# Zero-fill of the expert row table: two fills in flight on alternating semaphores, with the SP store/fill loops unrolled

A Trainium2 kernel in raw Bass, reviewed for correctness before it was run.

## The reference

~~~python
import numpy as np
import jax
import jax.numpy as jnp
def _softmax(x, axis=-1):
    return jax.nn.softmax(x, axis=axis)
def _gelu(x):
    return jax.nn.gelu(x, approximate=True)
def _silu(x):
    return jax.nn.silu(x)
def _sigmoid(x):
    return jax.nn.sigmoid(x)
def _layernorm(x, axis=-1, eps=1e-05):
    m = jnp.mean(x, axis=axis, keepdims=True)
    v = jnp.var(x, axis=axis, keepdims=True)
    return (x - m) / jnp.sqrt(v + eps)
def _scatter_add(tgt, idx, src, axis=0):
    return tgt.at[idx].add(src)
def _segment_sum(src, seg, n):
    return jax.ops.segment_sum(src, seg, n)
kernel_name = 'mk_lm_tower_d1_tok_ids512_r4_b3e938'
def setup_inputs(seed: int=0):
    np.random.seed(seed)
    _w = jnp.asarray
    def _rec_inputs():
        import jax
        import jax.numpy as jnp
        _rk = jax.random.key(seed)
        x = jax.random.randint(jax.random.fold_in(_rk, 1), (32, 96), 0, 31983, jnp.int32)
        return x
    x = _rec_inputs()
    def _L0_tok_setup():
        import jax, jax.numpy as jnp
        import numpy as np
        D_MODEL = 128
        D_FF = 512
        VOCAB = 8000
        B, N = (2, 96)
        EPS = 1e-06
        def positional_encoding(n, d):
            pos = np.arange(n)[:, None].astype(np.float64)
            i = np.arange(d)[None, :]
            ang = pos / np.power(10000.0, 2 * (i // 2) / np.float32(d))
            ang[:, 0::2] = np.sin(ang[:, 0::2])
            ang[:, 1::2] = np.cos(ang[:, 1::2])
            return jnp.asarray(ang, dtype=jnp.float32)
        def layer_norm(x, gamma, beta):
            mu = jnp.mean(x, axis=-1, keepdims=True)
            var = jnp.mean(jnp.square(x - mu), axis=-1, keepdims=True)
            return (x - mu) / jnp.sqrt(var + EPS) * gamma + beta
        key = jax.random.key(seed)
        ks = jax.random.split(key, 12)
        s = 0.02
        return {'tokens': jax.random.randint(ks[0], (B, N), 0, VOCAB, dtype=jnp.int32), 'emb': jax.random.normal(ks[1], (VOCAB, D_MODEL), jnp.float32) * s, 'Wq': jax.random.normal(ks[2], (D_MODEL, D_MODEL), jnp.float32) * s, 'bq': jnp.zeros((D_MODEL,), jnp.float32), 'Wk': jax.random.normal(ks[3], (D_MODEL, D_MODEL), jnp.float32) * s, 'bk': jnp.zeros((D_MODEL,), jnp.float32), 'Wv': jax.random.normal(ks[4], (D_MODEL, D_MODEL), jnp.float32) * s, 'bv': jnp.zeros((D_MODEL,), jnp.float32), 'attn_scale': jax.random.normal(ks[5], (D_MODEL,), jnp.float32) * 0.05, 'Wo': jax.random.normal(ks[6], (D_MODEL, D_MODEL), jnp.float32) * s, 'bo': jnp.zeros((D_MODEL,), jnp.float32), 'g1': jnp.ones((D_MODEL,), jnp.float32), 'beta1': jnp.zeros((D_MODEL,), jnp.float32), 'W1': jax.random.normal(ks[7], (D_MODEL, D_FF), jnp.float32) * s, 'bf1': jnp.zeros((D_FF,), jnp.float32), 'W2': jax.random.normal(ks[8], (D_FF, D_MODEL), jnp.float32) * s, 'bf2': jnp.zeros((D_MODEL,), jnp.float32), 'g2': jnp.ones((D_MODEL,), jnp.float32), 'beta2': jnp.zeros((D_MODEL,), jnp.float32)}
    _L0_tok_all = _L0_tok_setup()
    _L0_tok_in = {k: v for k, v in _L0_tok_all.items() if k in ('emb', 'Wq', 'bq', 'Wk', 'bk', 'Wv', 'bv', 'attn_scale', 'Wo', 'bo', 'g1', 'beta1', 'W1', 'bf1', 'W2', 'bf2', 'g2', 'beta2')}
    del _L0_tok_all
    def _L0_attn_setup():
        import jax, jax.numpy as jnp
        import numpy as np
        B, T, K, H = (8, 256, 128, 8)
        key = jax.random.key(seed)
        kx, kq, kk, kv, ko = jax.random.split(key, 5)
        s = 0.02
        return {'x': jax.random.normal(kx, (B, T, K), dtype=jnp.float32), 'Wq': jax.random.normal(kq, (K * H, K), dtype=jnp.float32) * s, 'Wk': jax.random.normal(kk, (K * H, K), dtype=jnp.float32) * s, 'Wv': jax.random.normal(kv, (K * H, K), dtype=jnp.float32) * s, 'Wo': jax.random.normal(ko, (K, K * H), dtype=jnp.float32) * s}
    _L0_attn_all = _L0_attn_setup()
    _L0_attn_in = {k: v for k, v in _L0_attn_all.items() if k in ('Wq', 'Wk', 'Wv', 'Wo')}
    del _L0_attn_all
    def _L0_ffn_setup():
        import jax, jax.numpy as jnp
        import numpy as np
        D, E, DR, K, DFF, DSH = (128, 64, 64, 2, 512, 256)
        TEMP = 0.7
        SHARED_SCALE = 0.25
        EPS = 1e-05
        def _ln(x, g, b):
            m = jnp.mean(x, axis=-1, keepdims=True)
            v = jnp.mean(jnp.square(x - m), axis=-1, keepdims=True)
            return (x - m) * jax.lax.rsqrt(v + EPS) * g + b
        key = jax.random.key(seed)
        ks = jax.random.split(key, 16)
        s = 0.02
        return {'x': jax.random.normal(ks[0], (1, 128, D), dtype=jnp.float32), 'ln1_g': jnp.ones((D,), jnp.float32), 'ln1_b': jnp.zeros((D,), jnp.float32), 'Wr': jax.random.normal(ks[1], (D, DR), jnp.float32) * s, 'codebook': jax.random.normal(ks[2], (E, DR), jnp.float32), 'W1': jax.random.normal(ks[3], (E, D, DFF), jnp.float32) * s, 'b1': jnp.zeros((E, DFF), jnp.float32), 'W2': jax.random.normal(ks[4], (E, DFF, D), jnp.float32) * s, 'b2': jnp.zeros((E, D), jnp.float32), 'Ws1': jax.random.normal(ks[5], (D, DSH), jnp.float32) * s, 'bs1': jnp.zeros((DSH,), jnp.float32), 'Ws2': jax.random.normal(ks[6], (DSH, D), jnp.float32) * s, 'bs2': jnp.zeros((D,), jnp.float32), 'ffln_g': jnp.ones((D,), jnp.float32), 'ffln_b': jnp.zeros((D,), jnp.float32), 'Wf1': jax.random.normal(ks[7], (D, DFF), jnp.float32) * s, 'bf1': jnp.zeros((DFF,), jnp.float32), 'Wf2': jax.random.normal(ks[8], (DFF, D), jnp.float32) * s, 'bf2': jnp.zeros((D,), jnp.float32)}
    _L0_ffn_all = _L0_ffn_setup()
    _L0_ffn_in = {k: v for k, v in _L0_ffn_all.items() if k in ('ln1_g', 'ln1_b', 'Wr', 'codebook', 'W1', 'b1', 'W2', 'b2', 'Ws1', 'bs1', 'Ws2', 'bs2', 'ffln_g', 'ffln_b', 'Wf1', 'bf1', 'Wf2', 'bf2')}
    del _L0_ffn_all
    return {'x': x, 'L0_tok_emb': _L0_tok_in['emb'], 'L0_tok_Wq': _L0_tok_in['Wq'], 'L0_tok_bq': _L0_tok_in['bq'], 'L0_tok_Wk': _L0_tok_in['Wk'], 'L0_tok_bk': _L0_tok_in['bk'], 'L0_tok_Wv': _L0_tok_in['Wv'], 'L0_tok_bv': _L0_tok_in['bv'], 'L0_tok_attn_scale': _L0_tok_in['attn_scale'], 'L0_tok_Wo': _L0_tok_in['Wo'], 'L0_tok_bo': _L0_tok_in['bo'], 'L0_tok_g1': _L0_tok_in['g1'], 'L0_tok_beta1': _L0_tok_in['beta1'], 'L0_tok_W1': _L0_tok_in['W1'], 'L0_tok_bf1': _L0_tok_in['bf1'], 'L0_tok_W2': _L0_tok_in['W2'], 'L0_tok_bf2': _L0_tok_in['bf2'], 'L0_tok_g2': _L0_tok_in['g2'], 'L0_tok_beta2': _L0_tok_in['beta2'], 'L0_attn_Wq': _L0_attn_in['Wq'], 'L0_attn_Wk': _L0_attn_in['Wk'], 'L0_attn_Wv': _L0_attn_in['Wv'], 'L0_attn_Wo': _L0_attn_in['Wo'], 'L0_ffn_ln1_g': _L0_ffn_in['ln1_g'], 'L0_ffn_ln1_b': _L0_ffn_in['ln1_b'], 'L0_ffn_Wr': _L0_ffn_in['Wr'], 'L0_ffn_codebook': _L0_ffn_in['codebook'], 'L0_ffn_W1': _L0_ffn_in['W1'], 'L0_ffn_b1': _L0_ffn_in['b1'], 'L0_ffn_W2': _L0_ffn_in['W2'], 'L0_ffn_b2': _L0_ffn_in['b2'], 'L0_ffn_Ws1': _L0_ffn_in['Ws1'], 'L0_ffn_bs1': _L0_ffn_in['bs1'], 'L0_ffn_Ws2': _L0_ffn_in['Ws2'], 'L0_ffn_bs2': _L0_ffn_in['bs2'], 'L0_ffn_ffln_g': _L0_ffn_in['ffln_g'], 'L0_ffn_ffln_b': _L0_ffn_in['ffln_b'], 'L0_ffn_Wf1': _L0_ffn_in['Wf1'], 'L0_ffn_bf1': _L0_ffn_in['bf1'], 'L0_ffn_Wf2': _L0_ffn_in['Wf2'], 'L0_ffn_bf2': _L0_ffn_in['bf2']}
def reference(x, L0_tok_emb, L0_tok_Wq, L0_tok_bq, L0_tok_Wk, L0_tok_bk, L0_tok_Wv, L0_tok_bv, L0_tok_attn_scale, L0_tok_Wo, L0_tok_bo, L0_tok_g1, L0_tok_beta1, L0_tok_W1, L0_tok_bf1, L0_tok_W2, L0_tok_bf2, L0_tok_g2, L0_tok_beta2, L0_attn_Wq, L0_attn_Wk, L0_attn_Wv, L0_attn_Wo, L0_ffn_ln1_g, L0_ffn_ln1_b, L0_ffn_Wr, L0_ffn_codebook, L0_ffn_W1, L0_ffn_b1, L0_ffn_W2, L0_ffn_b2, L0_ffn_Ws1, L0_ffn_bs1, L0_ffn_Ws2, L0_ffn_bs2, L0_ffn_ffln_g, L0_ffn_ffln_b, L0_ffn_Wf1, L0_ffn_bf1, L0_ffn_Wf2, L0_ffn_bf2):
    import jax
    import jax.numpy as jnp
    def _L0_tok_ref(tokens, emb, Wq, bq, Wk, bk, Wv, bv, attn_scale, Wo, bo, g1, beta1, W1, bf1, W2, bf2, g2, beta2):
        import jax, jax.numpy as jnp
        import numpy as np
        D_MODEL = 128
        D_FF = 512
        VOCAB = 8000
        B, N = (2, 96)
        EPS = 1e-06
        def positional_encoding(n, d):
            pos = np.arange(n)[:, None].astype(np.float64)
            i = np.arange(d)[None, :]
            ang = pos / np.power(10000.0, 2 * (i // 2) / np.float32(d))
            ang[:, 0::2] = np.sin(ang[:, 0::2])
            ang[:, 1::2] = np.cos(ang[:, 1::2])
            return jnp.asarray(ang, dtype=jnp.float32)
        def layer_norm(x, gamma, beta):
            mu = jnp.mean(x, axis=-1, keepdims=True)
            var = jnp.mean(jnp.square(x - mu), axis=-1, keepdims=True)
            return (x - mu) / jnp.sqrt(var + EPS) * gamma + beta
        x = emb[tokens] * jnp.sqrt(jnp.float32(D_MODEL))
        x = x + positional_encoding(N, D_MODEL)[None, :, :]
        q = x @ Wq + bq
        k = x @ Wk + bk
        v = x @ Wv + bv
        scores = jnp.einsum('d,bijd->bij', attn_scale, jnp.tanh(q[:, :, None, :] + k[:, None, :, :]))
        weights = jax.nn.softmax(scores, axis=-1)
        attn = jnp.einsum('bij,bjd->bid', weights, v)
        attn = attn @ Wo + bo
        x = layer_norm(x + attn, g1, beta1)
        h = jax.nn.relu(x @ W1 + bf1)
        y = h @ W2 + bf2
        return layer_norm(x + y, g2, beta2)
    def _L0_attn_ref(x, Wq, Wk, Wv, Wo):
        import jax, jax.numpy as jnp
        import numpy as np
        B, T, K, H = (8, 256, 128, 8)
        b, t, k = x.shape
        h = H
        scale = k ** 0.25
        def proj(W):
            return (x @ W.T).reshape(b, t, h, k).transpose(0, 2, 1, 3)
        q = proj(Wq) / scale
        kk_ = proj(Wk) / scale
        v = proj(Wv)
        dot = jnp.einsum('bhtd,bhsd->bhts', q, kk_)
        causal = jnp.tril(jnp.ones((t, t), dtype=bool))
        dot = jnp.where(causal[None, None], dot, -jnp.inf)
        attn = jax.nn.softmax(dot, axis=-1)
        out = jnp.einsum('bhts,bhsd->bhtd', attn, v)
        out = out.transpose(0, 2, 1, 3).reshape(b, t, h * k)
        return out @ Wo.T
    def _L0_ffn_ref(x, ln1_g, ln1_b, Wr, codebook, W1, b1, W2, b2, Ws1, bs1, Ws2, bs2, ffln_g, ffln_b, Wf1, bf1, Wf2, bf2):
        import jax, jax.numpy as jnp
        import numpy as np
        D, E, DR, K, DFF, DSH = (128, 64, 64, 2, 512, 256)
        TEMP = 0.7
        SHARED_SCALE = 0.25
        EPS = 1e-05
        def _ln(x, g, b):
            m = jnp.mean(x, axis=-1, keepdims=True)
            v = jnp.mean(jnp.square(x - m), axis=-1, keepdims=True)
            return (x - m) * jax.lax.rsqrt(v + EPS) * g + b
        B, S, _ = x.shape
        T = B * S
        h = _ln(x, ln1_g, ln1_b).reshape(T, D)
        r = h @ Wr
        logits = r @ codebook.T / TEMP
        probs = jax.nn.softmax(logits, axis=-1)
        vals, idx = jax.lax.top_k(probs, K)
        w = vals / jnp.sum(vals, axis=-1, keepdims=True)
        combine = jnp.zeros((T, E), x.dtype).at[jnp.arange(T)[:, None], idx].set(w)
        eh = jax.nn.silu(jnp.einsum('td,edf->tef', h, W1) + b1)
        eo = jnp.einsum('tef,efd->ted', eh, W2) + b2
        moe = jnp.einsum('te,ted->td', combine, eo)
        shared = (jax.nn.silu(h @ Ws1 + bs1) @ Ws2 + bs2) * SHARED_SCALE
        hmoe = (moe + shared).reshape(B, S, D)
        f = _ln(hmoe, ffln_g, ffln_b)
        f = jax.nn.silu(f @ Wf1 + bf1) @ Wf2 + bf2
        return x + hmoe + f
    h = _L0_tok_ref(x, L0_tok_emb, L0_tok_Wq, L0_tok_bq, L0_tok_Wk, L0_tok_bk, L0_tok_Wv, L0_tok_bv, L0_tok_attn_scale, L0_tok_Wo, L0_tok_bo, L0_tok_g1, L0_tok_beta1, L0_tok_W1, L0_tok_bf1, L0_tok_W2, L0_tok_bf2, L0_tok_g2, L0_tok_beta2)
    h = h + _L0_attn_ref(_layernorm(h, axis=-1), L0_attn_Wq, L0_attn_Wk, L0_attn_Wv, L0_attn_Wo)
    h = h + _L0_ffn_ref(_layernorm(h, axis=-1), L0_ffn_ln1_g, L0_ffn_ln1_b, L0_ffn_Wr, L0_ffn_codebook, L0_ffn_W1, L0_ffn_b1, L0_ffn_W2, L0_ffn_b2, L0_ffn_Ws1, L0_ffn_bs1, L0_ffn_Ws2, L0_ffn_bs2, L0_ffn_ffln_g, L0_ffn_ffln_b, L0_ffn_Wf1, L0_ffn_bf1, L0_ffn_Wf2, L0_ffn_bf2)
    return h
_drawn_inputs = setup_inputs
def setup_inputs(seed=0):
    import zlib
    import numpy as np
    out = dict(_drawn_inputs(seed))
    spreads = {'L0_tok_bq': (0.0, 2.0),
     'L0_tok_bk': (0.0, 2.0),
     'L0_tok_bv': (0.0, 0.1),
     'L0_tok_bo': (0.0, 0.1),
     'L0_tok_g1': (1.0, 0.2),
     'L0_tok_beta1': (0.0, 0.1),
     'L0_tok_bf1': (0.0, 0.293),
     'L0_tok_bf2': (0.0, 0.1),
     'L0_tok_g2': (1.0, 0.2),
     'L0_tok_beta2': (0.0, 0.1),
     'L0_ffn_ln1_g': (1.0, 0.557),
     'L0_ffn_ln1_b': (0.0, 0.561),
     'L0_ffn_b1': (0.0, 0.784),
     'L0_ffn_b2': (0.0, 0.1),
     'L0_ffn_bs1': (0.0, 0.8),
     'L0_ffn_bs2': (0.0, 0.609),
     'L0_ffn_ffln_g': (1.0, 0.6),
     'L0_ffn_ffln_b': (0.0, 2.0),
     'L0_ffn_bf1': (0.0, 0.662),
     'L0_ffn_bf2': (0.0, 0.1)}
    factors = {'L0_tok_Wq': 198.462,
     'L0_tok_Wk': 37.719,
     'L0_tok_attn_scale': 37.6,
     'L0_attn_Wq': 8.0,
     'L0_attn_Wk': 8.0,
     'L0_ffn_Ws1': 8.0,
     'L0_ffn_Ws2': 8.0}
    for name, (base, spread) in spreads.items():
        noise = np.random.default_rng([zlib.crc32(name.encode()), seed]).standard_normal(out[name].shape)
        drawn = base * np.exp(spread * noise) if base else spread * noise
        out[name] = jnp.asarray(drawn.astype(out[name].dtype))
    for name, factor in factors.items():
        out[name] = (out[name] * factor).astype(out[name].dtype)
    return out
~~~

## The kernel before

This version passed the check below.

Parts that the change does not touch are left out, as marked.

~~~python
from contextlib import ExitStack
import concourse.bass as bass
import numpy as np
from concourse import mybir
F32 = mybir.dt.float32
BF16 = mybir.dt.bfloat16
I32 = mybir.dt.int32
U32 = mybir.dt.uint32
ACT = mybir.ActivationFunctionType
ALU = mybir.AluOpType
AX = mybir.AxisListType
B, N, D = 32, 96, 128
G = 2
PAIRS = B // G
TN = G * N
T = B * N
VOCAB, DFF, H = 8000, 512, 8
FC = DFF // D
E, DR, TOPK, DSH = 64, 64, 2, 256
SC2 = DSH // D
TILE = 128
SLOTS = 16
ROWS_AHEAD = 8
BLOCK = 8
FIXED = 49
LEAST = 3
MOST = -(-((T * TOPK - E) // TILE + E - FIXED) // BLOCK)
MAXT = FIXED + MOST * BLOCK
RESULT_SEMS = 8
SINGLE = 4
ROWS4, TILES3 = 4, 3
NT = T // TILE
NB = NT // G
NBT = G * TILE
RELAY = BLOCK + 1
PAGES = E * T // TILE
FILLS = PAIRS
FILLS_AHEAD = 4
HALF = T // FILLS // 2
DC = D + 1
NO_ID = 8192
SHARED_LATE = 4
RESIDUALS = 3
ROWS_FIRST = 1
QG = 4
SPLIT = 2
QM = N // (QG * SPLIT)
CQ = 3
CPB = QM // CQ
CH = G * CPB
CW = SPLIT * QG * CQ * N
TRING = 4
EARLY = 2
VC = D + 2
EPS_TOK, EPS = 1e-6, 1e-5
SCALE = 1.0 / float(D) ** 0.5
TEMP = 0.7
SHARED = 0.25
MASKED = 2.0 ** 100
WCOLS = 2 * DFF + FC + D
ROWS = ["bo", "g2", "beta2", "bs2", "fbf2"]
FIRST, PAST = -1, PAIRS + 6
SHARED_EARLY = 3
BIG_ORDER = [
# ... lines 65 to 69 left out
T_ORDER = [
    (2, "p1_turn"), (5, "tn_turn"), (3, "xa_turn"), (0, "xs_turn"), (2, "x1_turn"),
]
YA_ORDER = [
# ... lines 74 to 96 left out
BIG_USE, T_USE, YA_USE = (numbered(order) for order in (BIG_ORDER, T_ORDER, YA_ORDER))
for j in range(SHARED_EARLY, NB - SHARED_LATE):
    BIG_USE[f"shared {j}", PAIRS - 1] = len(BIG_USE)
def program(nc, io, out):
    with ExitStack() as ctx:
        def sb(name, shape, dt=F32):
            return ctx.enter_context(nc.sbuf_tensor(name, shape, dt))
        def ps(name):
            return ctx.enter_context(nc.psum_tensor(name, [128, 512], F32))
        rows_dram = nc.dram_tensor("rows_dram", ((PAGES + 1) * TILE, DC), F32).ap()
        x_dram = nc.dram_tensor("x_dram", (T, D), F32).ap()
        eo_dram = nc.dram_tensor("eo_dram", (TOPK * T, D), F32).ap()
# ... lines 109 to 156 left out
        choice = sb("choice", [N, B * TOPK])
        res = sb("res", [128, PAIRS, G, D])
        xr = res[:, :, :, :].rearrange("p a g d -> p (a g d)")[:, 0:NT * D].rearrange("p (j n) -> p j n", j=NB)
        hall = sb("hall", [D, PAIRS, TN])
        gaps = sb("gaps", [N, PAIRS * G])
        gaps_t = sb("gaps_t", [128, NT])
        gap_e = sb("gap_e", [128, NT])
        base_e = sb("base_e", [128, NT])
        wts = sb("wts", [128, NT, TOPK])
        rows_now = sb("rows_now", [N, G * TOPK, DC])
        slots = sb("slots", [N, PAIRS * G * TOPK], I32)
        hm = sb("hm", [128, G, D])
        emb = sb("emb", [N, G, D])
# ... lines 170 to 191 left out
        pr_all = kept[:, 2 * H * D:].rearrange("p (a n) -> p a n", n=N)
        ysh = kept[:, 0:NT * D].rearrange("p (j n) -> p j n", j=NB)
        pr = pr_all[0:N, :, :]
        prT_all = sb("prT", [128, G * H * N])
        prT = prT_all[0:N, :].rearrange("p (a n) -> p a n", n=N)
        hrow = [prT_all[:, r * DC:(r + 1) * DC] for r in range(ROWS_AHEAD)]
        mx2 = sb("mx2", [N, G * H])
        es2 = sb("es2", [N, G * H])
# ... lines 200 to 203 left out
        topi = sb("topi", [N, G, 8], U32)
        topf = sb("topf", [N, PAIRS * G * TOPK])
        oh = sb("oh", [N, G, TOPK, E])
        ohs = sb("ohs", [N, G, E])
# ... lines 208 to 210 left out
        rank = sb("rank", [N, G * TOPK])
        slotf = sb("slotf", [N, PAIRS * G * TOPK])
        stat = {n: sb("stat_" + n, [N, G, 6]) for n in ("x1", "x2", "h0", "h1")}
        mv = {n: sb("mv_" + n, [N, G, 2]) for n in ("x1", "x2", "h0", "h1")}
# ... lines 215 to 226 left out
        ui = sb("ui", [MAXT, 1], I32)
        tinfo = sb("tinfo", [MAXT, 4])
        ttab = sb("ttab", [1, 2 * MAXT + 2], I32)
        toff = sb("toff", [TILE, ROWS_AHEAD], I32)
        hbT = sb("hbT", [D, 2, TILE])
        act_h = sb("act_h", [D, 2, DFF])
        zeros = act_h[:, :, :].rearrange("p a n -> p (a n)")
        ring = [arena[:, i * CW:(i + 1) * CW] for i in range(TRING)]
        er = arena[:, 0:NT * TOPK * D].rearrange("p (a j d) -> p a j d", a=NB, j=G * TOPK)
# ... lines 236 to 241 left out
        fn = gT_cols[:, 8 * D:10 * D].rearrange("p (g d) -> p g d", g=G)
        fstat = sb("fstat", [128, G, 6])
        fmv = sb("fmv", [128, G, 2])
        fve = sb("fve", [128, G])
        frstd = sb("frstd", [128, G])
        b_s, b_qk, b_o, b_t, b_y = ps("b_s"), ps("b_qk"), ps("b_o"), ps("b_t"), ps("b_y")
        big = [ps("big0"), ps("big1"), ps("big2")]
        p_score = b_s[:, 0:SPLIT * N].rearrange("p (s n) -> p s n", s=SPLIT)
        p_q = b_qk[:, 0:TN]
        p_k = b_qk[:, TN:2 * TN]
        p_vp = b_y[0:N, 0:G * D].rearrange("p (g n) -> p g n", g=G)
        p_rT = b_y[0:DR, 0:TN]
        p_lg = b_y[0:N, 288:288 + G * E].rearrange("p (g e) -> p g e", g=G)
        p_att = b_y[0:N, 0:G * VC].rearrange("p (g n) -> p g n", g=G)
        p_y = b_y[0:N, 0:G * D].rearrange("p (g n) -> p g n", g=G)
        p_ranks = b_y[0:N, 320:320 + G * E]
        p_rank = p_ranks.rearrange("p (g n) -> p g n", g=G)
        p_o = b_o[0:N, 0:G * D].rearrange("p (g n) -> p g n", g=G)
        s = {n: ctx.enter_context(nc.semaphore("s_" + n)) for n in [
            "ids", "ld_a", "ld_b", "late", "consts", "gate", "pool_c", "setup_mm", "setup",
            "raw_mm", "raw_ev", "emb0", "emb1", "emb2", "xs", "kept", "xs_t", "qk", "queries", "add", "tanh", "score",
            "nmax", "exp1", "p1t", "vp", "att", "x1h", "x1_t", "x1T", "f", "y2",
            "h0_rows", "xa", "xa_t", "hg", "hv", "s2", "rs2", "pn",
            "nmax2", "halved", "t2", "o_init", "att2", "res", "tn", "tn_t", "r", "lg",
            "hot", "ohs", "cum", "oh", "rank_ps", "slot", "tid", "scat", "gap_e", "chain",
            "big0_ev", "big1_ev", "big2_ev", "t_ev", "ya_ev",
            *[f"{m}_{n}" for m in ("var", "rstd") for n in ("x1", "x2", "h0", "h1")],
            "x_st", "relaid", "gaps_t", "ysh", "cnt", "tinfo", "trow", "ttab", "zeros", "filled", "x_back", "toff",
            *[f"w{i}" for i in range(SLOTS)], *[f"{n}{r}" for n in ("h", "st") for r in range(ROWS_AHEAD)],
            "tr", "hbT", "g1", "silu", "g2", "eo",
            *[f"er{i}" for i in range(RESULT_SEMS)], "sh_ps", "sh", "ys", "fve", "frstd", "fn", "fT_ps",
            "fT", "f1", "fa", "f2", "of", "out"]}
        s_w = [s[f"w{i}"] for i in range(SLOTS)]
        s_h, s_st = ([s[f"{n}{r}"] for r in range(ROWS_AHEAD)] for n in ("h", "st"))
        s_big = [s["big0_ev"], s["big1_ev"], s["big2_ev"]]
        block = ctx.enter_context(nc.Block())
        def gate(eng, sem, value):
            eng.wait_ge(sem, value)
            eng.sem_inc(s["gate"], 1)
        def bank(p, what):
            return big[BIG_USE[what, p] % 3]
        def bank_free(p, what):
            use = BIG_USE[what, p]
            return s_big[use % 3], use // 3
        def big_read(p, what):
            use = BIG_USE[what, p]
            return s_big[use % 3], use // 3 + 1
        def shared_bank(j):
            return bank(PAIRS - 1, f"shared {j}") if j < NB - SHARED_LATE else big[j % 2]
        def blocks_less(eng, n):
            at = MAXT + n
            return eng.value_load(ttab[0:1, at:at + 1], min_val=LEAST - n, max_val=MOST - n)
        def number(t):
            return t if known(t) else t[0] * BLOCK + (FIXED + t[1])
        def of_ring(t, size):
            return (t if known(t) else FIXED + t[1]) % size
        def uses(t, size):
            if known(t):
                return t // size + 1
            r = FIXED + t[1]
            return t[0] + len(range(r % size, FIXED, size)) + 1
        def later(t, n):
            return t + n if t + n < FIXED else (0, t + n - FIXED)
        def result_sem(j):
            return j if j < SINGLE else SINGLE + (j - SINGLE) // 2
        def next_tile(t):
            if known(t):
                return t + 1 if t + 1 < FIXED else (0, 0)
            return (t[0], t[1] + 1) if t[1] + 1 < BLOCK else (t[0] + 1, 0)
        def tile_less(t, n):
            if known(t):
                return t - n
            if t[1] >= n:
                return (t[0], t[1] - n)
            return (t[0] - 1, t[1] - n + BLOCK) if not known(t[0]) or t[0] > 0 else FIXED + t[1] - n
        def load_rows(eng, t):
            r = of_ring(t, ROWS_AHEAD)
            page = eng.value_load(ttab[0:1, bass.ds(number(t) + (MAXT + 2), 1)], min_val=0, max_val=PAGES)
            eng.dma_start(hrow[r], rows_dram.rearrange("(t p) c -> t p c", p=TILE)[bass.ds(page, 1), :, :]
                         .rearrange("a p c -> (a p) c")).then_inc(s_h[r], 16)
# ... lines 322 to 326 left out
        def _(sp):
            def load(dst, src, sem):
                sp.dma_start(dst, src).then_inc(sem, 16)
            load(tok_i[:, :], io["x"], s["ids"])
            load(ident[:, :], io["ident"], s["ld_a"])
            load(pe_rows[:, :], io["pe"], s["ld_a"])
            load(wqk[:, 0, :], io["L0_tok_Wq"], s["ld_a"])
            load(wqk[:, 1, :], io["L0_tok_Wk"], s["ld_a"])
            load(cols[:, :], io["cols"], s["ld_a"])
            sp.wait_ge(s["emb0"], 16 * G)
            load(wvT[:, :], io["tok_WvT"], s["ld_b"])
            load(wo[:, :], io["L0_tok_Wo"], s["ld_b"])
            for n in ROWS:
                load(rows[n][:, :], io["row_" + n].partition_broadcast(128), s["ld_b"])
            for i, n in enumerate(["Wq", "Wk", "Wv", "WoT"]):
                load(raw[:, i, :].rearrange("p (h d) -> p h d", h=H),
                     io["attn_" + n].rearrange("(h k) d -> k h d", h=H), s["late"])
            load(w1[:, :], io["L0_tok_W1"], s["late"])
            load(w2[:, :, :], io["L0_tok_W2"].rearrange("(c p) n -> p c n", p=D), s["late"])
            load(mask[:, :], io["mask"], s["late"])
            load(wr[:, :], io["L0_ffn_Wr"], s["late"])
            load(cbT[:, :], io["cbT"], s["late"])
            load(tri[:, :], io["tri"], s["late"])
            load(shift_eye[:, :], io["shift_eye"], s["late"])
            load(ws1[:, :], io["L0_ffn_Ws1"], s["late"])
            load(ws2[:, :, :], io["L0_ffn_Ws2"].rearrange("(c p) n -> p c n", p=D), s["late"])
            load(wf1[:, :], io["L0_ffn_Wf1"], s["late"])
            load(wf2[:, :, :], io["L0_ffn_Wf2"].rearrange("(c p) n -> p c n", p=D), s["late"])
            sp.wait_ge(s["zeros"], 1)
            def fill(f, before=None):
                if before is not None:
                    gate(sp, s["filled"], before)
                parts = rows_dram[0:PAGES * TILE, :].rearrange("(e q r) c -> q e (r c)", e=E, r=HALF)
                for h in range(2):
                    sp.dma_start(
                        parts[bass.ds(f * 2 + h, 1), :, :].rearrange("q e (a n) -> (q e) a n", a=FILLS),
                        zeros[h * E:(h + 1) * E, 0:HALF * DC // FILLS].unsqueeze(1)
                        .to_broadcast([E, FILLS, HALF * DC // FILLS])).then_inc(s["filled"], 16)
            def store_x(p):
                gate(sp, s["res"], p + 1)
                sp.dma_start(x_dram[bass.ds(p * TN, TN), :].rearrange("(g n) d -> n g d", g=G),
                             pair_of(res, p)).then_inc(s["x_st"], 16)
            sp.wait_ge(s["ya_ev"], YA_USE["attend1", 0] + 1)
            sp.dma_start(rows_dram[PAGES * TILE:, :], zeros[:, 0:DC]).then_inc(s["filled"], 16)
            for f in range(FILLS_AHEAD):
                fill(f, 32 * f + 16)
            store_x(0)
            with sp.Fori(1, FILLS - FILLS_AHEAD + 1) as p:
                store_x(p)
                fill(p + (FILLS_AHEAD - 1), 32 * (p + (FILLS_AHEAD - 1)) + 16)
            with sp.Fori(FILLS - FILLS_AHEAD + 1, PAIRS) as p:
                store_x(p)
            sp.wait_ge(s["ttab"], 1)
            def load_expert(t):
                slot = of_ring(t, SLOTS)
                e = sp.value_load(ttab[0:1, bass.ds(number(t), 1)], min_val=0, max_val=E - 1)
                sp.dma_start(wslot[:, slot, :], io["wpack"][bass.ds(e, 1), :, :]).then_inc(s_w[slot], 16)
            def next_expert(t):
                if known(t):
                    sp.wait_ge(s["eo"], t + 1)
                else:
                    gate(sp, s["eo"], number(t) + 1)
                load_expert(later(t, SLOTS) if known(t) else (t[0] + 1, t[1]))
            for t in range(ROWS_FIRST):
                load_expert(t)
            sp.wait_ge(s["scat"], 16 * TOPK * B)
            load_rows(sp, 0)
            for t in range(1, ROWS_AHEAD):
                load_rows(sp, t)
                load_expert(t + ROWS_FIRST - 1)
            for t in range(ROWS_AHEAD + ROWS_FIRST - 1, SLOTS):
                load_expert(t)
            for t in range(FIXED):
                if t == BLOCK:
                    sp.wait_ge(s["x_st"], 16 * PAIRS)
                    load(xr.rearrange("p j (g d) -> p (j g) d", g=G), x_dram.rearrange("(q r) d -> r q d", r=TILE),
                         s["x_back"])
                if t + SLOTS < FIXED + BLOCK:
                    next_expert(t)
            blocks = blocks_less(sp, 0)
            with sp.Fori(0, blocks - 1) as v:
                for r in range(BLOCK):
                    next_expert((v, r))
            for r in range(ROWS_AHEAD):
                gate(sp, s_st[of_ring((0, r), ROWS_AHEAD)], (blocks + (uses((0, r), ROWS_AHEAD) - 1)) * 16)
            def load_results(first, past):
                load(er[:, first:past, :, :].rearrange("p a (g k) d -> p (a g) (k d)", k=TOPK),
# ... lines 414 to 419 left out
            def store_out(p):
                gate(sp, s["of"], p + 1)
                sp.dma_start(out.rearrange("b n d -> (b n) d")[bass.ds(p * NBT, NBT), :]
                             .rearrange("(g r) d -> r g d", g=G), of[:, :, :]).then_inc(s["out"], 16)
            store_out(0)
            with sp.Fori(1, NB) as p:
                store_out(p)
            sp.wait_ge(s["out"], 16 * NB)
        @block.gpsimd
        def _(pool):
# ... lines 430 to 433 left out
            def gather_rows(dst, index, sem):
                pool.indirect_dma_start(
                    dst, None, io["L0_tok_emb"], bass.IndirectOffsetOnAxis(ap=index.bitcast(U32), axis=0),
                    bounds_check=VOCAB - 1, oob_is_err=False).then_inc(sem, 16)
            pool.wait_ge(s["ids"], 17)
            for p in range(EARLY):
                for g in range(G):
                    b = p * G + g
                    gather_rows(res[0:N, p, g, :], eidx[:, b:b + 1], s[f"emb{p}"])
            pool.memset(halves[:, 2 * G:], 0.5)
            pool.memset(base_e[:, :], float(np.exp(1.0 / TEMP)))
# ... lines 445 to 450 left out
            pool.iota(iota_t[:, :], [[1, 1]], base=0, channel_multiplier=1,
                      allow_small_or_imprecise_dtypes=True).then_inc(s["pool_c"], 1)
            pool.memset(zeros, 0.0).then_inc(s["zeros"], 1)
            def setup(p):
                if p:
# ... lines 456 to 459 left out
            def keep_x(p):
                if p == 0:
                    pool.wait_ge(s["setup"], 1)
                pool.wait_ge(s["xs"], p + 1)
                pool.tensor_tensor(pair_of(res, p), xs[:, :, :], v_bias[:, :].unsqueeze(1).to_broadcast([N, G, D]),
                                   ALU.add).then_inc(s["kept"], 1)
            def gather_emb(p, g):
                if p < EARLY:
                    return
                if g == 0:
                    wait(pool, s["xs"], p if p > EARLY else 0)
                b = p * G + g
                gather_rows(emb[:, g, :], eidx[:, b:b + 1], s["emb2"])
# ... lines 473 to 479 left out
            def normalise(p, k):
                pool.wait_ge(s["rs2"], 4 * p + k + 1)
                v = pr[:, 4 * k:4 * k + 4, :]
                pool.tensor_tensor(v, v, rs2[:, 4 * k:4 * k + 4].unsqueeze(2).to_broadcast([N, 4, N]),
                                   ALU.mult).then_inc(s["pn"], 1)
            def residual(p):
                pool.wait_ge(s["tn"], p + 1)
                for g in range(G):
                    last = pool.tensor_scalar(pair_of(res, p)[:, g, :], tn[:, g, :], grow[:, g:g + 1],
                                              mv["h1"][:, g, 0:1], ALU.mult, ALU.add)
                last.then_inc(s["res"], 1)
            def cum_pair(p):
                pool.wait_ge(s["rank_ps"], p + 1)
                pool.tensor_tensor(cums[:, 0, :], cums[:, 1, :], ohs[:, 1, :], ALU.add).then_inc(s["cum"], 1)
            def both_hot(p):
                wait(pool, s["cum"], p)
                pool.wait_ge(s["hot"], p + 1)
                pool.tensor_tensor(ohs[:, :, :], oh[:, :, 0, :], oh[:, :, 1, :], ALU.add).then_inc(s["ohs"], 1)
            def counted(p):
                pool.wait_ge(s["ohs"], p + 1)
                pool.tensor_tensor(cums[:, 1, :], cums[:, 0, :], ohs[:, 0, :], ALU.add).then_inc(s["oh"], 1)
            def keep_rows(p):
                wait(pool, s["scat"], p * 16 * G * TOPK)
                pool.wait_ge(s["tn"], p + 1)
                pool.tensor_copy(rows_now[:, :, 0:D].rearrange("p (g k) d -> p g k d", g=G),
                                 tn[:, :, :].unsqueeze(2).to_broadcast([N, G, TOPK, D]))
                pool.tensor_copy(rows_now[:, :, D], of_pair(choice, p)).then_inc(s["tid"], 1)
            def scatter_rows(p, g):
                if g == 0:
                    pool.wait_ge(s["tid"], p + 1)
                    pool.wait_ge(s["filled"], 32 * p + 48)
                    pool.wait_ge(s["slot"], p + 1)
                for k in range(TOPK):
                    j = g * TOPK + k
                    at_col = p * G * TOPK + j
                    pool.indirect_dma_start(
                        rows_dram, bass.IndirectOffsetOnAxis(ap=slots[:, at_col:at_col + 1].bitcast(U32), axis=0),
                        rows_now[:, j, :], None, bounds_check=E * T - 1,
                        oob_is_err=False).then_inc(s["scat"], 16)
            def body(n):
                at(n, 0, keep_x)
                at(n, -1, gather_emb, 0)
                at(n, 4, normalise, 3)
                at(n, 2, root, "x1")
                at(n, 5, both_hot)
                at(n, 5, counted)
                at(n, -1, gather_emb, 1)
                at(n, 5, keep_rows)
                at(n, 3, normalise, 0)
                at(n, 4, roots_h1)
                at(n, 5, scatter_rows, 0)
                at(n, 5, cum_pair)
                at(n, 4, residual)
                at(n, 2, setup)
                at(n, 2, root, "x2")
                at(n, 3, normalise, 1)
                at(n, 2, root, "h0")
                at(n, 3, normalise, 2)
                at(n, 5, scatter_rows, 1)
            in_turns(body)
            def store_rows(t):
                if known(t):
                    pool.wait_ge(s["eo"], t + 1)
                else:
                    gate(pool, s["eo"], number(t) + 1)
                r = of_ring(t, ROWS_AHEAD)
                pool.indirect_dma_start(
                    eo_dram, bass.IndirectOffsetOnAxis(ap=toff[:, r:r + 1].bitcast(U32), axis=0),
                    eo[r], None, bounds_check=TOPK * T - 1, oob_is_err=False).then_inc(s_st[r], 16)
            def weigh():
                pool.wait_ge(s["gaps_t"], 1)
                pool.tensor_tensor(gap_e[:, :], base_e[:, :], gaps_t[:, :], ALU.pow).then_inc(s["gap_e"], 1)
            for t in range(FIXED):
                store_rows(t)
                if t == RELAY + 3:
                    weigh()
            blocks = blocks_less(pool, 0)
            with pool.Fori(0, blocks) as v:
                for r in range(BLOCK):
                    store_rows((v, r))
# ... lines 560 to 565 left out
        def _(act):
# ... lines 567 to 596 left out
            def products(p):
                if p:
                    return
                for i in range(4):
                    act.wait_ge(s["raw_mm"], i + 1)
                    act.activation((mh if i < 2 else vo)[:, (i % 2) * 512:(i % 2 + 1) * 512],
                                   [big[0], big[1], big[2], b_o][i][:, :], ACT.Identity,
                                   scale=-SCALE if i < 2 else 1.0).then_inc(s["raw_ev"], 1)
            def xaT_copy(p):
                wait(act, s["hv"], 4 * p)
# ... lines 607 to 622 left out
                wait(act, s["t2"], 4 * p - 3 + k)
                act.wait_ge(s["nmax2"], 4 * p + k + 1)
                for j in range(4):
                    h = 4 * k + j
                    last = act.activation(pr[:, h, :], bank(p, f"scores {k}")[0:N, j * N:(j + 1) * N], ACT.Exp,
                                          bias=mx2[:, h:h + 1], scale=-1.0, accum_out=es2[:, h:h + 1])
                last.then_inc(big_read(p, f"scores {k}")[0], 1)
            def prT_copy(p, k):
                wait(act, s["att2"], 4 * p - 3 + k)
                act.wait_ge(s["t2"], 4 * p + k + 1)
                act.activation(prT[:, 4 * k:4 * k + 4, :].rearrange("p a n -> p (a n)"),
                               bank(p, f"pr_turn {k}")[0:N, 0:4 * N], ACT.Identity)\
                    .then_inc(big_read(p, f"pr_turn {k}")[0], 1)
            def hT_affine(p):
                act.wait_ge(s["tn_t"], p + 1)
                act.activation(hall[:, p, :], b_t[:, 0:TN],
                               ACT.Identity, bias=ln1_b, scale=ln1_g).then_inc(s["t_ev"], 1)
            def v_copy(p):
                wait(act, s["att"], p)
                act.wait_ge(s["vp"], p + 1)
                act.activation(vrow[:, :, 0:D], p_vp, ACT.Identity).then_inc(s["ya_ev"], 1)
            def rT_copy(p):
                wait(act, s["lg"], p)
                act.wait_ge(s["r"], p + 1)
                act.activation(rT[:, :], p_rT, ACT.Identity).then_inc(s["ya_ev"], 1)
            def silu_shared(j):
                if j == 0:
                    act.wait_ge(s["filled"], 16 + 32 * FILLS)
                    act.preload_act_table(ACT.Silu)
                if j >= 2:
                    act.wait_ge(s["ys"], j - 1)
                act.wait_ge(s["sh_ps"], j + 1)
                for c in range(SC2):
                    last = act.activation(sh[:, j % 2, c, :], shared_bank(j)[:, c * NBT:(c + 1) * NBT], ACT.Silu,
                                          bias=bs1[:, c:c + 1])
                last.then_inc(big_read(PAIRS - 1, f"shared {j}")[0] if j < NB - SHARED_LATE else s["sh"], 1)
            def body(n):
                at(n, 1, tanh, 1)
                at(n, 4, vv_copy, 1)
                at(n, 1, tanh, 2)
                at(n, 4, exp2, 1)
                at(n, 4, vv_copy, 2)
                at(n, 1, tanh, 3)
                at(n, 5, hT_affine)
                at(n, 4, exp2, 2)
                at(n, 4, vv_copy, 3)
                at(n, 5, rT_copy)
                at(n, 4, exp2, 3)
                at(n, 3, xaT_copy)
                at(n, 4, prT_copy, 0)
                at(n, 4, prT_copy, 1)
                at(n, 1, tanh, 4)
                at(n, 3, g_copy, 0)
                at(n, 3, g_copy, 1)
                at(n, 4, prT_copy, 2)
# ... lines 678 to 697 left out
            def next_rows(t):
                if known(t):
                    act.wait_ge(s["toff"], t + 1)
                else:
                    gate(act, s["toff"], number(t) + 1)
                load_rows(act, later(t, ROWS_AHEAD) if known(t) else (t[0] + 1, t[1]))
            for j in range(2, NB - SHARED_LATE):
                silu_shared(j)
# ... lines 706 to 716 left out
            blocks = blocks_less(act, 0)
            with act.Fori(0, blocks - 1) as v:
                for r in range(BLOCK):
                    silu((v, r))
# ... lines 721 to 740 left out
            step(1)
            with act.Fori(2, NB) as j:
                step(j)
            silu_last(NB - 1)
        @block.vector
        def _(dve):
# ... lines 747 to 773 left out
            def queries(p):
                wait(dve, s["add"], p * CH)
                dve.wait_ge(s["qk"], p + 1)
                dve.tensor_scalar(qT[:, :], p_q, bqk[:, :], None, ALU.add).then_inc(s["queries"], 1)
            def add(p, c):
                if c == 0:
# ... lines 780 to 784 left out
                dve.tensor_tensor(
                    ring[c % TRING].rearrange("p (x m n) -> p x m n", m=CQ, n=N),
                    qv.unsqueeze(3).to_broadcast([D, SPLIT * QG, CQ, N]),
                    kv.unsqueeze(1).unsqueeze(1).to_broadcast([D, SPLIT * QG, CQ, N]), ALU.add)\
                    .then_inc(s["add"], 1)
            def x_rows(p):
                wait(dve, s["xs_t"], p)
                wait(dve, s["kept"], p)
                if p < EARLY:
                    dve.wait_ge(s[f"emb{p}"], 16 * G)
                else:
                    dve.wait_ge(s["emb2"], 16 * G * (p - (EARLY - 1)))
                dve.scalar_tensor_tensor(xs[:, :, :], pair_of(res, p) if p < EARLY else emb[:, :, :],
                                         float(np.float32(D) ** np.float32(0.5)),
                                         pe_rows[:, :].unsqueeze(1).to_broadcast([N, G, D]),
                                         ALU.mult, ALU.add).then_inc(s["xs"], 1)
            def setup(p):
# ... lines 802 to 804 left out
                dve.wait_ge(s["ld_b"], 16 * (2 + len(ROWS)))
                dve.tensor_scalar(bs2q[:, :], rows["bs2"][:, :], SHARED, None, ALU.mult)
                dve.tensor_copy(wvo[:, :], big[0][:, 0:D])
                dve.tensor_tensor(v_bias[:, :], big[0][0:N, D:2 * D], row["bo"][:, :], ALU.add)\
# ... lines 809 to 823 left out
            def means(p, n):
                if n == "h1":
                    wait(dve, s["res"], p)
                ch.wait_for("stat_" + n)
                for g in range(G):
# ... lines 829 to 931 left out
            def ranks(p):
# ... lines 933 to 942 left out
                ch.wait()
                dve.tensor_scalar(of_pair(slots, p), of_pair(slotf, p), 1.0, None, ALU.mult).then_inc(s["slot"], 1)
            def shared_rows(j):
                dve.wait_ge(s["ys"], j + 1)
                dve.scalar_tensor_tensor(ysh[:, j, :].rearrange("p (g d) -> p g d", g=G),
                                         [b_s, b_qk][j % 2][:, 0:NBT].rearrange("p (g d) -> p g d", g=G), SHARED,
                                         bs2q[:, :].unsqueeze(1).to_broadcast([128, G, D]), ALU.mult, ALU.add)\
                    .then_inc(s["ysh"], 1)
            def body(n):
                at(n, 4, mask_max, 2)
# ... lines 953 to 997 left out
            in_turns(body)
            dve.wait_ge(s["cnt"], 1)
            ch.link(dve.tensor_scalar(cnti[:, :], b_t[0:MAXT, 0:E], float(TILE - 1), None, ALU.add))
            ch.wait()
# ... lines 1002 to 1033 left out
            for n in range(2):
                last = dve.tensor_scalar(tinfo[:, 1 + n:2 + n], tcol[:, 6:7], float(LEAST), float(n),
                                         ALU.max, ALU.subtract)
            last.then_inc(s["tinfo"], 1)
            dve.wait_ge(s["trow"], 1)
            dve.tensor_copy(ttab[0:1, :], b_y[0:1, 0:2 * MAXT + 2]).then_inc(s["ttab"], 1)
            dve.wait_ge(s["ttab"], 1)
            for j in range(2, NB - SHARED_LATE):
                shared_rows(j)
            def hb_affine(t):
# ... lines 1044 to 1049 left out
                dve.tensor_scalar(toff[:, r:r + 1], hrow[r][:, D:DC], float(NO_ID), None, ALU.add)\
                    .then_inc(s["toff"], 1)
            def eo_copy(t):
                dve.wait_ge(s["g2"], number(t) + 1)
# ... lines 1054 to 1056 left out
            def take_relaid():
                dve.wait_ge(s["relaid"], 1)
                dve.tensor_copy(gaps_t[:, :].rearrange("p (m a) -> p a m", a=TILES3),
                                b_y[:, NT * TOPK:NT * (TOPK + 1)].rearrange("p (a m) -> p a m", a=TILES3))\
                    .then_inc(s["gaps_t"], 1)
            def weights(i):
                if i == 0:
# ... lines 1064 to 1071 left out
            def add_fbf2(i):
                if i == 0:
                    dve.wait_ge(s["x_back"], 16)
                for j in range(3 * i, 3 * i + 3):
                    v = xr[:, j, :].rearrange("p (g d) -> p g d", g=G)
# ... lines 1077 to 1100 left out
            def mixture(j):
# ... lines 1102 to 1115 left out
                ch.wait()
                dve.tensor_scalar(fve[:, :], fmv[:, :, 1], EPS, None, ALU.add).then_inc(s["fve"], 1)
                ch.link(dve.tensor_tensor(rh[j % RESIDUALS], hm[:, :, :], xr[:, j, :].rearrange("p (g d) -> p g d", g=G),
                                          ALU.add))
# ... lines 1120 to 1144 left out
        def _(pe):
# ... lines 1146 to 1319 left out
            def shared1(j):
                if j < NB - SHARED_LATE:
                    pe.wait_ge(*bank_free(PAIRS - 1, f"shared {j}"))
                elif j >= NB - SHARED_LATE + 2:
                    pe.wait_ge(s["sh"], j - 1 - (NB - SHARED_LATE))
# ... lines 1325 to 1328 left out
            def shared2(j):
                if j == 0:
                    pe.wait_ge(s["exp1"], PAIRS)
                elif j == 1:
                    pe.wait_ge(s["add"], CH * PAIRS)
                else:
                    pe.wait_ge(s["ysh"], j - 1)
                if j < NB - SHARED_LATE:
                    pe.wait_ge(*big_read(PAIRS - 1, f"shared {j}"))
                else:
                    pe.wait_ge(s["sh"], j + 1 - (NB - SHARED_LATE))
# ... lines 1340 to 1397 left out
            shared1(3)
            pe.wait_ge(s["cum"], PAIRS)
            pe.wait_ge(s["slot"], PAIRS)
            pe.matmul(b_t[0:MAXT, 0:E], ones[:, 0:MAXT], cum, start=True, stop=True).then_inc(s["cnt"], 1)
            shared2(2)
            shared1(4)
            shared2(3)
            pe.wait_ge(s["tinfo"], 1)
            for c, at_col in ((0, 0), (3, MAXT + 2)):
                pe.matmul(b_y[0:1, at_col:at_col + MAXT], tinfo[:, c:c + 1], ident[0:MAXT, 0:MAXT],
                          start=True, stop=True)
            for i in range(2):
                last = pe.matmul(b_y[0:1, MAXT + i:MAXT + i + 1], tinfo[:, 1 + i:2 + i],
                                 ident[0:MAXT, 0:1], start=True, stop=True)
            last.then_inc(s["trow"], 1)
            for j in range(5, NB - SHARED_LATE):
                shared1(j)
                shared2(j - 1)
            shared2(NB - SHARED_LATE - 1)
            def relay():
                pe.wait_ge(s["slot"], PAIRS)
                apart = gaps[:, :].rearrange("p (m b) -> p m b", b=ROWS4)
                m = NT // TILES3
                for a in range(TILES3):
                    for b in (a, a + 1):
                        eye = shift_eye[:, N + a * TILE - b * N:N + a * TILE - b * N + TILE]
                        last = pe.matmul(b_y[:, NT * TOPK + a * m:NT * TOPK + (a + 1) * m], eye, apart[:, :, b],
                                         start=(b == a), stop=(b > a))
                last.then_inc(s["relaid"], 1)
            def tile_turn(t):
                if not known(t) or t > 0:
# ... lines 1429 to 1459 left out
            for j in range(NB - SHARED_LATE - 3, NB - SHARED_LATE):
                pe.wait_ge(*big_read(PAIRS - 1, f"shared {j}"))
            pe.wait_ge(s["ysh"], NB - SHARED_LATE)
            for t in range(FIXED):
                expert1(t)
# ... lines 1465 to 1490 left out
            def last2(j):
                if known(j) and j == 0:
                    pe.wait_ge(s["ysh"], NB)
                else:
                    pe.wait_ge(s["of"], j)
# ... lines 1496 to 1553 left out
def kernel(**inputs):
# ... lines 1555 to 1558 left out
    io = {n: nc.dram_tensor("in_" + n, a.shape, mybir.dt.from_np(a.dtype), kind="ExternalInput").ap()
          for n, a in arrays.items()}
    out = nc.dram_tensor("out", (B, N, D), F32, kind="ExternalOutput").ap()
# ... lines 1562 to 1565 left out
~~~

## The change

The change lets two zero-fills of `rows_dram` be in flight where the old code allowed one. Even fills count on `filled`, after the pad page's 16, and odd fills count on the new `filled1`. Fill f is issued once fill f-2 has landed, so each semaphore carries one fill at a time. Because the semaphore now depends on the parity of f, the SP loops over pairs become Python loops, and the readers in `scatter_rows` and `silu_shared` wait on both counts.

~~~diff
--- before.py
+++ after.py
@@ -265,9 +265,9 @@
             "nmax2", "halved", "t2", "o_init", "att2", "res", "tn", "tn_t", "r", "lg",
             "hot", "ohs", "cum", "oh", "rank_ps", "slot", "tid", "scat", "gap_e", "chain",
             "big0_ev", "big1_ev", "big2_ev", "t_ev", "ya_ev",
             *[f"{m}_{n}" for m in ("var", "rstd") for n in ("x1", "x2", "h0", "h1")],
-            "x_st", "relaid", "gaps_t", "ysh", "cnt", "tinfo", "trow", "ttab", "zeros", "filled", "x_back", "toff",
+            "x_st", "relaid", "gaps_t", "ysh", "cnt", "tinfo", "trow", "ttab", "zeros", "filled", "filled1", "x_back", "toff",
             *[f"w{i}" for i in range(SLOTS)], *[f"{n}{r}" for n in ("h", "st") for r in range(ROWS_AHEAD)],
             "tr", "hbT", "g1", "silu", "g2", "eo",
             *[f"er{i}" for i in range(RESULT_SEMS)], "sh_ps", "sh", "ys", "fve", "frstd", "fn", "fT_ps",
             "fT", "f1", "fa", "f2", "of", "out"]}
@@ -290,8 +290,10 @@
             return bank(PAIRS - 1, f"shared {j}") if j < NB - SHARED_LATE else big[j % 2]
         def blocks_less(eng, n):
             at = MAXT + n
             return eng.value_load(ttab[0:1, at:at + 1], min_val=LEAST - n, max_val=MOST - n)
+        def fill_done(f):
+            return (s["filled1"], 32 * (f // 2 + 1)) if f % 2 else (s["filled"], 16 + 32 * (f // 2 + 1))
         def number(t):
             return t if known(t) else t[0] * BLOCK + (FIXED + t[1])
         def of_ring(t, size):
             return (t if known(t) else FIXED + t[1]) % size
@@ -352,30 +354,32 @@
             load(ws2[:, :, :], io["L0_ffn_Ws2"].rearrange("(c p) n -> p c n", p=D), s["late"])
             load(wf1[:, :], io["L0_ffn_Wf1"], s["late"])
             load(wf2[:, :, :], io["L0_ffn_Wf2"].rearrange("(c p) n -> p c n", p=D), s["late"])
             sp.wait_ge(s["zeros"], 1)
-            def fill(f, before=None):
-                if before is not None:
-                    gate(sp, s["filled"], before)
+            def fill(f):
+                if f == 1:
+                    sp.wait_ge(s["filled"], 16)
+                elif f >= 2:
+                    sp.wait_ge(*fill_done(f - 2))
                 parts = rows_dram[0:PAGES * TILE, :].rearrange("(e q r) c -> q e (r c)", e=E, r=HALF)
                 for h in range(2):
                     sp.dma_start(
                         parts[bass.ds(f * 2 + h, 1), :, :].rearrange("q e (a n) -> (q e) a n", a=FILLS),
                         zeros[h * E:(h + 1) * E, 0:HALF * DC // FILLS].unsqueeze(1)
-                        .to_broadcast([E, FILLS, HALF * DC // FILLS])).then_inc(s["filled"], 16)
+                        .to_broadcast([E, FILLS, HALF * DC // FILLS])).then_inc(fill_done(f)[0], 16)
             def store_x(p):
-                gate(sp, s["res"], p + 1)
+                sp.wait_ge(s["res"], p + 1)
                 sp.dma_start(x_dram[bass.ds(p * TN, TN), :].rearrange("(g n) d -> n g d", g=G),
                              pair_of(res, p)).then_inc(s["x_st"], 16)
             sp.wait_ge(s["ya_ev"], YA_USE["attend1", 0] + 1)
             sp.dma_start(rows_dram[PAGES * TILE:, :], zeros[:, 0:DC]).then_inc(s["filled"], 16)
             for f in range(FILLS_AHEAD):
-                fill(f, 32 * f + 16)
+                fill(f)
             store_x(0)
-            with sp.Fori(1, FILLS - FILLS_AHEAD + 1) as p:
+            for p in range(1, FILLS - FILLS_AHEAD + 1):
                 store_x(p)
-                fill(p + (FILLS_AHEAD - 1), 32 * (p + (FILLS_AHEAD - 1)) + 16)
-            with sp.Fori(FILLS - FILLS_AHEAD + 1, PAIRS) as p:
+                fill(p + (FILLS_AHEAD - 1))
+            for p in range(FILLS - FILLS_AHEAD + 1, PAIRS):
                 store_x(p)
             sp.wait_ge(s["ttab"], 1)
             def load_expert(t):
                 slot = of_ring(t, SLOTS)
@@ -506,9 +510,11 @@
                 pool.tensor_copy(rows_now[:, :, D], of_pair(choice, p)).then_inc(s["tid"], 1)
             def scatter_rows(p, g):
                 if g == 0:
                     pool.wait_ge(s["tid"], p + 1)
-                    pool.wait_ge(s["filled"], 32 * p + 48)
+                    if p:
+                        pool.wait_ge(*fill_done(p - 1))
+                    pool.wait_ge(*fill_done(p))
                     pool.wait_ge(s["slot"], p + 1)
                 for k in range(TOPK):
                     j = g * TOPK + k
                     at_col = p * G * TOPK + j
@@ -646,9 +652,10 @@
                 act.wait_ge(s["r"], p + 1)
                 act.activation(rT[:, :], p_rT, ACT.Identity).then_inc(s["ya_ev"], 1)
             def silu_shared(j):
                 if j == 0:
-                    act.wait_ge(s["filled"], 16 + 32 * FILLS)
+                    act.wait_ge(*fill_done(FILLS - 2))
+                    act.wait_ge(*fill_done(FILLS - 1))
                     act.preload_act_table(ACT.Silu)
                 if j >= 2:
                     act.wait_ge(s["ys"], j - 1)
                 act.wait_ge(s["sh_ps"], j + 1)
~~~

## The check

The check is the build for the chip, then a run in the instruction-level simulator with its race detector on. The run must end, and the outputs must be finite and agree with the reference within bounds. The ways it can end:

A. it passes
B. a data race: two accesses to the same memory (SBUF, PSUM or DRAM) that nothing orders, a PSUM bank conflict among them
C. a semaphore race: a wait that different increments can meet, or an increment or clear that is not ordered with a wait and can change what the wait sees
D. deadlock or hang: instructions wait on each other for ever, whether the build finds the cycle, the simulator stops, or the run times out
E. NaN or inf turns up in an output or on the way
F. wrong values: finite, but they differ from the reference by more than the check allows
G. a read of memory that was never written or still holds another tile's data, or an access out of bounds
H. the build refuses the kernel: no space, an operand or instruction that the hardware rules do not allow, or a check of the builder such as low-precision accumulation
I. the chip stops the program with an error

## The review, before the run

**Start of the fill sequence.** SP issues the pad page with `.then_inc(s["filled"], 16)`. `fill(0)` then issues two more DMAs on `filled`, since `fill_done(0)[0]` is that semaphore. The old code held fill 0 back with `fill(f, 32 * f + 16)`, a wait for 16. The new `fill` has no branch for `f == 0`, so pad, half 0 and half 1 can all be in flight, with 48 increments outstanding on one semaphore.

`fill(1)` then runs `sp.wait_ge(s["filled"], 16)`, evidently meant as "the pad page has landed". Any of the three DMAs can supply that 16, or a mixture of their per-engine increments. The Trainium skill's DMA page says a queue does not order completion between DMAs, and that two DMAs in flight sharing one semaphore make a partial count ambiguous. No other line orders the pad page before fill 0.

No data depends on this wait: fill 1 writes other rows and only reads `zeros`. The values would come out right, but the wait itself can be met by different increments. The rest of the kernel avoids this pattern: `emb0`/`emb1`, `w0..15`, `h0..7` and `st0..7` are per buffer or ring slot. This line deserves the least trust.

**Later fills.**
- `fill(2)` waits `filled >= 48`, which is pad plus both halves of fill 0, the whole amount outstanding.
- `fill(3)` waits `filled1 >= 32`, all of fill 1.
- For f >= 2 each semaphore has only one fill outstanding, and the wait asks for all of it. These are unambiguous.

**Totals.** Even fills end at 16 + 32·8 = 272 and odd fills at 256. `fill_done(14)` is 272 and `fill_done(15)` is 256. Their sum is 528, the old `16 + 32 * FILLS`.

**Scatter against fill.** `scatter_rows(p)` waits for `fill_done(p - 1)` and `fill_done(p)`. Each fill is issued after fill f-2 landed, so this covers fills 0..p. Pad is inside every even target, and for p = 0 the target 48 includes it. Increments from fill 2 cannot disturb the Pool wait for 48, because fill 2 is issued only after 48 was reached. Safe.

**DRAM overlap.** HALF is 96. Fill f covers rows f·192 to f·192+191 of each expert's 3072-row region, so fills f and f+1 are disjoint. The two interleaved halves of one fill already ran together in the passing version. Pad lies past `PAGES * TILE`. Safe.

**`zeros`, aliasing `act_h`.** ACT waits for both final counts in `silu_shared(0)`, ahead of the expert phase. The source width 96·129/16 = 774 fits in the 1024 columns. Safe.

**Python parity test.** `f % 2` and `if p` need integers. The SP loops are now Python loops. Pool's `scatter_rows` runs under `in_turns`, the helper whose ACT bodies index `BIG_USE[what, p]`, so p is an integer there. Safe.

**Progress.** `store_x(p)` waits for `res >= p + 1`. Pool reaches `residual(p)` after `scatter_rows(p - 1)`, which needs fill p-1. SP issues fill p+3 after `store_x(p)`, so fill p-1 was issued several steps earlier. The sequence 4 + 12 covers all 16 fills and 16 stores. No cycle.

**Removed gates.** `gate` only adds an increment after the wait. In the unrolled code a plain `wait_ge` with a constant gives the same order. `x_st` still totals 16·16 before `x_back`.

**Build.** The list now holds 145 semaphores, under the 256 on the core, of which some are reserved. Access patterns keep their shapes with integer offsets. Numerics are untouched.

The only suspicion no line closes is the wait for 16 on `filled`. It would pass only if the detector treated same-queue DMA completions as ordered.

A 0.13, B 0.03, C 0.79, D 0.02, E 0.00, F 0.01, G 0.01, H 0.01, I 0.00

Forecast: C

## The result

The version failed with a semaphore race.

~~~text
SemaphoreRace: SP (I-87) waits for semaphore $182 s_filled >= 16, which can be met by SP (I-83) (incremented it to 16) and also by SP (I-85) (incremented it to 48): on hardware the wait may pass after either.
~~~

## The repair

A later version passed the same check. Against the failing version:

~~~diff
--- before.py
+++ after.py
@@ -350,19 +350,19 @@
             load(cbT[:, :], io["cbT"], s["late"])
             load(tri[:, :], io["tri"], s["late"])
             load(shift_eye[:, :], io["shift_eye"], s["late"])
             load(ws1[:, :], io["L0_ffn_Ws1"], s["late"])
             load(ws2[:, :, :], io["L0_ffn_Ws2"].rearrange("(c p) n -> p c n", p=D), s["late"])
             load(wf1[:, :], io["L0_ffn_Wf1"], s["late"])
             load(wf2[:, :, :], io["L0_ffn_Wf2"].rearrange("(c p) n -> p c n", p=D), s["late"])
             sp.wait_ge(s["zeros"], 1)
             def fill(f):
-                if f == 1:
+                if f == 0:
                     sp.wait_ge(s["filled"], 16)
                 elif f >= 2:
                     sp.wait_ge(*fill_done(f - 2))
                 parts = rows_dram[0:PAGES * TILE, :].rearrange("(e q r) c -> q e (r c)", e=E, r=HALF)
                 for h in range(2):
                     sp.dma_start(
                         parts[bass.ds(f * 2 + h, 1), :, :].rearrange("q e (a n) -> (q e) a n", a=FILLS),
                         zeros[h * E:(h + 1) * E, 0:HALF * DC // FILLS].unsqueeze(1)
                         .to_broadcast([E, FILLS, HALF * DC // FILLS])).then_inc(fill_done(f)[0], 16)
~~~

## Why

**The fault.** Two printed lines cause it together. SP issues the pad page with `sp.dma_start(rows_dram[PAGES * TILE:, :], zeros[:, 0:DC]).then_inc(s["filled"], 16)`. The new `fill` then opens with `if f == 1:` / `sp.wait_ge(s["filled"], 16)` and has no branch for `f == 0`. `fill(0)` therefore issues at once, and `fill_done(0)[0]` sends its increments to the same semaphore, `filled`.

**Order on SP, with the count that `filled` has once everything issued so far has landed.**
1. The pad page is issued; it takes `filled` to 16.
2. `fill(0)`, half `h = 0`, is issued; it takes the count to 32.
3. `fill(0)`, half `h = 1`, is issued; it takes the count to 48.
4. `fill(1)` waits for `filled >= 16`.

At step 4 all three DMAs may be in flight, and nothing makes the pad page finish before fill 0's first increments arrive. The message matches this arithmetic. I-83 "incremented it to 16", which is the first 16 on `filled`, so it is the pad page. I-85 "incremented it to 48", which is 16 + 2·16, so it is the second half of fill 0. I-87 waits for 16 on SP, and the only wait for that value in the changed code is the one in `fill(1)`. The wait asks for 16 of a possible 48, so passing it does not say which DMA has landed.

The version before did not have this. `fill(0, 16)` waited for the pad page before anything else was counted on `filled`, and each later fill waited for everything issued so far.

**The repair.** One line changes: `if f == 1:` becomes `if f == 0:`. The wait for 16 now stands between the pad page and fill 0, when the pad page is the only DMA outstanding on `filled`. Only its 16 can meet the wait. Fill 1 needs no wait of its own: it follows fill 0 in SP's program order, and it counts on `filled1`, where nothing is outstanding. Fills 0 and 1 can still run together, so the intended overlap stays. The pad page no longer overlaps fill 0.

This removes the ambiguity itself; it does not hide the wait from the checker.

**What has nothing to do with it.** The repaired version passed with everything else unchanged. That clears the parity rule in `fill_done`, the waits on `fill_done(f - 2)`, the unrolled SP loops, the plain `wait_ge` in place of `gate` in `store_x`, and the new waits in `scatter_rows` and `silu_shared`.

**What is not settled.** The message reports this race alone, and no comparison of the failing version's output values is shown. Deleting the wait for 16 altogether, so that the first wait on `filled` is for the full 48, would also leave no partial count. That variant was not run.

## On a chip

The wait really can pass early on a chip: the Trainium skill's DMA page says that DMAs on one queue need not complete in order and that, of two in flight on one semaphore, the later one's early increments can fill the count awaited for the earlier. By the printed code no wrong data should follow, because fill 1 writes other rows and only reads `zeros`, and every later wait on `filled` asks for at least 48, which includes the pad page. The failing version was not run on a chip.

## The review in hindsight

The review was right in both letter and line. The deciding step was to list what could be outstanding on `filled` when `fill(1)` waits: "pad, half 0 and half 1 can all be in flight, with 48 increments outstanding on one semaphore". Setting 16 against 48 is the same comparison that the tool's message makes.

It also kept the data question apart from the semaphore question. It found that no bytes depended on the wait and still forecast a semaphore race instead of a pass, a data race or wrong values.

The waits it closed were closed by the right test. `fill(2)` asks for 48 of 48 and `fill(3)` for 32 of 32. The repaired version passed with those waits untouched.

## What to carry to other kernels

When a change lets more DMAs be in flight, write down for every wait the count its semaphore would have if every DMA that can be issued before the awaited value is reached had landed. A wait for less than that total can be met by the wrong DMA, even where all of them are issued by one engine in program order. Check the first trips by hand, above all where a one-off transfer shares a semaphore with the start of a series. A wait that protects no data still fails this check if different increments can meet it.
